# A change to a kernel

A Trainium2 kernel in raw Bass. Each change is traced through the code before it is run; then its result is given, and at the end why.

## The inputs

From the reference program:

~~~python
kernel_name = 'mk_prb_d1_jaxref_r8_3d9be5'
~~~

The reference program's inputs, by name, type and shape:

~~~text
L0_attn_x: float32 [16, 256, 128]
L0_attn_Wq: float32 [8, 8]
L0_attn_Wk: float32 [8, 8]
L0_attn_Wv: float32 [8, 8]
L0_ffn_gate_w: float32 [128, 16]
L0_ffn_gate_b: float32 [16]
L0_ffn_w1: float32 [16, 128, 176]
L0_ffn_b1: float32 [16, 176]
L0_ffn_w3: float32 [16, 128, 176]
L0_ffn_b3: float32 [16, 176]
L0_ffn_w2: float32 [16, 176, 128]
L0_ffn_b2: float32 [16, 128]
L0_ffn_sw1: float32 [128, 352]
L0_ffn_sb1: float32 [352]
L0_ffn_sw3: float32 [128, 352]
L0_ffn_sb3: float32 [352]
L0_ffn_sw2: float32 [352, 128]
L0_ffn_sb2: float32 [128]
~~~

## The kernel

This version passes the check below. Parts that the changes do not touch are left out, as marked.

~~~python
import concourse.bass as bass
from concourse import mybir
from contextlib import ExitStack
ALU = mybir.AluOpType
ACT = mybir.ActivationFunctionType
AX = mybir.AxisListType
F32 = mybir.dt.float32
F32R = mybir.dt.float32r
BF16 = mybir.dt.bfloat16
I32 = mybir.dt.int32
U32 = mybir.dt.uint32
P = 128
C, T = 16, 256
N = C * T
NT = N // P
GT = 4
NG = NT // GT
GW = GT * P
QT = 2 * GT
POOLED = (4, 5)
HT = NT // 2
H, D = 16, 8
NE, F = 16, 176
FH = F // 2
FP = 96
SP3 = 112
F2 = 2 * F
SF = 352
SCH = [(0, 128), (128, 128), (256, 96)]
NB = len(SCH)
NS = (2 * N + NE * (P - 1)) // P
UN = 12
HELD = 4
ROW = P + 16
TOK, CWT = P + 1, P + 2
RS = N // P + 1
ND = NS - 2 * N // P
NSL = NE * RS + ND
NZ = NE + ND
CL, NC = 2, NT // 2
YX = 8
DONE = (HT, HT + 8, HT + 12, HT + 14, NT)
LV = len(DONE) + 1
TAIL = tuple((c, 2) for c in range(0, C - 2, 2)) + ((C - 2, 1), (C - 1, 1))
TAIL_PE = (0, 1)
TAIL_DVE = (2, 3, 4, 5, 6, 7, 8)
TAIL_OUT = (2, 3, 0, 1, 6)
TAIL_SP = (4, 5, 7, 8)
COVER = tuple((2 * t * P + NE * (P - 1)) // P for t in DONE)
FETCH = {59: 0, 61: 1, 63: 2, 65: 3, 74: 4, 76: 5}
LOOPED = 60
NW = 11
KEPT = 4
RAW = 8
WP = P - 1
EARLY = ((2, 3), (5, 6))
EG = 7
G_BANK = (4, 7)
PACE_UP = {0: 4, 1: 5, 4: 6, 14: 8, 18: 9, 20: 10, 23: 11, 25: 12, 27: 13, 42: 16, 43: 17, 48: 18, 49: 19, 54: 20, 56: 21, 58: 22, 59: 23, 62: 24}
PACE_Y = {12: 1, 17: 2, 22: 3, 28: 4, 29: 5, 34: 6, 35: 7, 37: 8}
PACE_W = {21: 1, 24: 2, 26: 3, 31: 4, 40: 5, 44: 6, 50: 7, 53: 8, 57: 9, 60: 10}
PACE_Z = {10: 1, 16: 2, 39: 4, 46: 5, 52: 6}
EPS = 1e-5
BIG = 3.0e38
WQ = NE * F2 // NW
NBIAS = NE * F2
K_ID, K_BLK, K_U, K_ONE = 0, 128, 256, 384
K_REV = 512
K_SLOT = K_REV + NE
K_EOFF = K_SLOT + 1
K_TOK = K_EOFF + NE
K_TOK2 = K_TOK + NT
K_PAD = K_TOK2 + NT
K_FOLD = K_PAD + NZ
K_RND = K_FOLD + P
K_STEP = K_RND + LV * NE
K_GW = K_STEP + LV * NE
K_GB = K_GW + NE
K_SB = K_GB + NE
K_HL = K_SB + 2 * NB
KW = K_HL + NE
WARM = 9
NY = 2 * N + NZ * P
class Chain:
    def __init__(self, eng, sem):
        self.eng, self.sem, self.base, self.n = eng, sem, 0, 0
    def did(self, ins):
        ins.then_inc(self.sem, 1)
        self.n += 1
    def sync(self, ins=None):
        if ins is not None:
            self.did(ins)
        self.eng.wait_ge(self.sem, self.base + self.n)
    def turn(self, start, it, per):
        self.base, self.n = start + it * per, 0
    def after(self, total):
        self.base, self.n = 0, total
def build(nc, d):
    ctx = ExitStack()
    with ctx:
        def sb(name, shape, dt=F32):
            return ctx.enter_context(nc.sbuf_tensor(name, shape, dt))
        def sem(name):
            return ctx.enter_context(nc.semaphore(name))
        xslot = nc.dram_tensor("xslot", (NSL * P, ROW), F32).ap()
        ydram = nc.dram_tensor("ydram", (NY, P), F32).ap()
        vdram = nc.dram_tensor("vdram", (1, C * P), F32).ap()
        bdram = nc.dram_tensor("bdram", (2, NBIAS), F32).ap()
        kc = sb("kc", [P, KW])
        lbf = sb("lbf", [P, P], BF16)
        obf = sb("obf", [P, P], BF16)
        X = sb("X", [P, NT, P])
        XR = sb("XR", [P, NT, ROW])
# ... lines 114 to 145 left out
        cum = sb("cum", [P, 2, NE, HT], BF16)
        gate = sb("gate", [P, 8, NT * NE])
        lg, ex, lg2, m1, m2, eq = (gate[:, k].rearrange("p (t e) -> p t e", e=NE) for k in range(6))
        keep = gate[:, 7, 0:NE * HT].rearrange("p (e t) -> p e t", t=HT)
        Vb = gate[:, 0:4].rearrange("p k w -> p (k w)").rearrange("p (c e) -> p c e", c=C)
        sm = sb("sm", [P, 8, NT])
        se = gate[:, 6, 0:3 * LV * NE].rearrange("p (k w) -> p k w", k=3)
        mxa = sb("mxa", [P, 2 * H])
        ntl = sb("ntl", [P, LV * NE], I32)
        idx = sb("idx", [P, 2, NT], I32)
        ge = gate[0:NS, 5, 0:3 * LV * NE].rearrange("p (k w) -> p k w", k=3)
        sz = sb("sz", [P, LV * NE])
        slf = sb("slf", [NS, 2])
        emi = sb("emi", [2, NS], I32)
        padr = sb("padr", [1, NE], I32)
        sS = sb("sS", [P, 2, NB, GW])
        sG = w13l[:].bitcast(F32)[:, 0:2 * NB * GW].rearrange("p (b c w) -> p b c w", b=2, c=NB)
        vS = sb("vS", [C, P])
        def landing(c, w):
            flat, n = (XR[:].rearrange("p t r -> p (t r)"), c) if c < YX else (xnT, c - YX)
            return flat[:, n * 2 * CL * P:(n + w) * 2 * CL * P].rearrange("p (t k e) -> p t k e", k=2, e=P)
        RX = fw[:, 0:UN * ROW].rearrange("p (u r) -> p u r", r=ROW)
        prod_w = prod[:].rearrange("p b w -> p (b w)")
        sg = prod_w[:, 2 * P:2 * P + 2 * F].rearrange("p (b w) -> p b w", b=2)
        ra = prod_w[:, 2 * P + 2 * F:2 * P + 4 * F].rearrange("p (b w) -> p b w", b=2)
        Wk = fw[:, UN * ROW:UN * ROW + (UN + 4) * P]
        yb = Wk[:, 0:UN * P].rearrange("p (u e) -> p u e", e=P)
        raT = Wk[0:FH + 1, UN * P:(UN + 4) * P].rearrange("p (b w) -> p b w", b=2)
        PS = ctx.enter_context(nc.psum_tensor("PS", [P, 8, 512], F32))
        MX, MX2, R1, R2, SUM, CW1, CW2 = range(7)
        ident = kc[:, K_ID:K_ID + P]
        rev_b = kc[:, K_REV:K_REV + NE].rearrange("p (a e) -> p a e", a=1).to_broadcast([P, HT, NE])
        def over_e(col):
            return col.rearrange("p (t a) -> p t a", a=1).to_broadcast([P, HT, NE])
        l_x = [sem(f"l_x{g}") for g in range(NG)]
        l_kc, l_ws, l_sw, l_s2, l_w13, l_w2, l_b = (sem(n) for n in ("l_kc", "l_ws", "l_sw", "l_s2", "l_w13", "l_w2", "l_b"))
        cd, ca, cp = sem("cd"), sem("ca"), sem("cp")
        k_fz, k_bf, k_wbd, k_mbd, k_bh, k_bl, k_keep, k_warm = (sem(n) for n in ("k_fz", "k_bf", "k_wbd", "k_mbd", "k_bh", "k_bl", "k_keep", "k_warm"))
        d_bst, d_bup, d_fill, d_vs, d_vb = (sem(n) for n in ("d_bst", "d_bup", "d_fill", "d_vs", "d_vb"))
        s_var, s_std, s_rs, s_xn, s_xp, s_tp, s_xt = (sem(n) for n in ("s_var", "s_std", "s_rs", "s_xn", "s_xp", "s_tp", "s_xt"))
        s_gl, s_y, s_pr, s_m2 = (sem(n) for n in ("s_gl", "s_y", "s_pr", "s_m2"))
        s_lg, s_dl, s_ds, s_exg, s_exa, s_v, s_vs = (sem(n) for n in ("s_lg", "s_dl", "s_ds", "s_exg", "s_exa", "s_v", "s_vs"))
        s_cum, s_tot, s_rk, s_em, s_idx, s_cw, s_pad, s_sl, s_slt = (
            sem(n) for n in ("s_cum", "s_tot", "s_rk", "s_em", "s_idx", "s_cw", "s_pad", "s_sl", "s_slt"))
        s_up, s_sg, s_si, s_sm, s_z, s_za = (sem(n) for n in ("s_up", "s_sg", "s_si", "s_sm", "s_z", "s_za"))
        s_at, s_ax = sem("s_at"), sem("s_ax")
        k_s1, k_r1 = (sem(n) for n in ("k_s1", "k_r1"))
        d_sc = [[[sem(f"d_sc{k}{h}{q}") for q in range(2)] for h in range(2)] for k in range(2)]
        d_rx = [sem(f"d_rx{u}") for u in range(UN)]
        d_y = [sem(f"d_y{u}") for u in range(UN)]
        r_tp, r_xh, r_xl, r_up, r_sg, r_a, r_at, r_att, r_dn, r_y = (
            sem(n) for n in ("r_tp", "r_xh", "r_xl", "r_up", "r_sg", "r_a", "r_at", "r_att", "r_dn", "r_y"))
        d_yl = [sem(f"d_yl{i}") for i in range(len(TAIL))]
        d_o = sem("d_o")
        r_f, r_fs = sem("r_f"), sem("r_fs")
        p_gate = sem("p_gate")
        s_w, s_wh, s_wl = sem("s_w"), sem("s_wh"), sem("s_wl")
        s_f1, s_f2 = sem("s_f1"), sem("s_f2")
        x_v = d["x"].rearrange("(c p b) e -> p c (b e)", p=P, b=CL)
        out_v = d["out"].rearrange("(c p b) e -> p c (b e)", p=P, b=CL)
        y_v = ydram[0:2 * N, :].rearrange("(p t k) e -> p t k e", t=NT, k=2)
        xs_v = xslot.rearrange("(s p) r -> s p r", p=P)
        def steps(run, between={}):
            for j in range(-1, NS + 4):
                if j in between:
                    between[j]()
                run(j)
        def has(j):
            return 0 <= j < NS
        block = ctx.enter_context(nc.Block(no_gpsimd_drain=True))
        @block.sync
        def _(sp):
            def load_x(g):
                sp.dma_start(X[:, g * GT:(g + 1) * GT, :].rearrange("p (c b) e -> p c (b e)", b=CL),
                             x_v[:, g * GT // CL:(g + 1) * GT // CL, :]).then_inc(l_x[g], 16)
            for g in range(3):
                load_x(g)
            sp.dma_start(kc[:], d["kc"]).then_inc(l_kc, 16)
            load_x(3)
            sp.dma_start(sw13[:], d["sw13"]).then_inc(l_sw, 16)
# ... lines 226 to 249 left out
            sp.wait_ge(s_cw, 4)
            sp.dma_start(Vb.rearrange("p c e -> p (c e)"), vdram.to_broadcast([P, C * P])).then_inc(d_vb, 16)
            sp.wait_ge(d_bst, 32)
            sp.wait_ge(d_fill, 16 + 16 * NE)
# ... lines 254 to 256 left out
            def scattered(h):
                for k in range(2):
                    for q in range(2):
                        sp.wait_ge(d_sc[k][h][q], 16 * QT)
            held = [sp.alloc_register(f"slot{v}") for v in range(HELD)]
            def load(j, u, used):
                at = slice(j, j + 1) if isinstance(j, int) else bass.ds(j, 1)
                sp.reg_load(held[u % HELD], emi[1:2, at])
                if used is not None:
                    sp.wait_ge(d_y[u], 16 * used)
                sl = sp.snap(held[u % HELD], min_val=0, max_val=NSL - 1)
                sp.dma_start(RX[:, u, :], xs_v[bass.ds(sl, 1)].rearrange("s p r -> p (s r)")).then_inc(d_rx[u], 16)
            sp.wait_ge(s_w, KEPT)
            sp.wait_ge(s_em, 1)
            scattered(0)
            for u in range(UN):
                load(u, u, None)
            scattered(1)
            def fetch(i):
                c, w = TAIL[i]
                sp.dma_start(landing(c, w), y_v[:, c * CL:(c + w) * CL, :, :]).then_inc(d_yl[i], 16)
            with sp.Fori(1, LOOPED // UN) as it:
                for u in range(UN):
                    load(it * UN + u, u, it)
            fetch(FETCH[LOOPED - 1])
            for j in range(LOOPED, NS):
                load(j, j % UN, j // UN)
                if j in FETCH:
                    fetch(FETCH[j])
            for j in range(NS - UN, COVER[2]):
                sp.wait_ge(d_y[j % UN], 16 * (j // UN + 1))
            fetch(6)
            for j in range(COVER[2], COVER[3]):
                sp.wait_ge(d_y[j % UN], 16 * (j // UN + 1))
            fetch(7)
            for j in range(COVER[3], NS):
                sp.wait_ge(d_y[j % UN], 16 * (j // UN + 1))
            fetch(8)
            for i in TAIL_SP:
                c, w = TAIL[i]
                sp.wait_ge(s_f2, TAIL_DVE.index(i) + 1)
                sp.dma_start(out_v[:, c:c + w, :],
                             X[:, c * CL:(c + w) * CL, :].rearrange("p (c b) e -> p c (b e)", b=CL)).then_inc(d_o, 16)
            sp.wait_ge(d_o, 16 * len(TAIL))
        @block.gpsimd
        def _(pool):
            ch = Chain(pool, cp)
            def gate():
                pool.sem_inc(p_gate, 1)
            ch.sync(pool.memset(keep, 1.0))
            pool.memset(keep[:, :, 0:1], 0.0).then_inc(k_keep, 1)
            pool.memset(fz, 0.0).then_inc(k_fz, 1)
            pool.memset(XR[:, :, CWT + 1:ROW], 0.0)
            pool.memset(XR[:, :, P:P + 1], 1.0)
            pool.wait_ge(l_kc, 16)
            pool.tensor_copy(lbf[:], kc[:, K_U:K_U + P])
            pool.tensor_copy(eob[:], kc[0:2, K_HL:K_HL + NE])
            pool.tensor_copy(obf[:], kc[:, K_ONE:K_ONE + P]).then_inc(k_bf, 1)
            pool.wait_ge(k_fz, 1)
            pool.tensor_copy(fz.rearrange("p (s r) -> p s r", r=ROW)[:, :, TOK:TOK + 1].bitcast(I32),
                             kc[:, K_PAD:K_PAD + NZ].bitcast(I32).rearrange("p (s a) -> p s a", a=1)).then_inc(k_fz, 1)
            ch.did(pool.tensor_copy(XR[:, :, TOK:TOK + 1].bitcast(I32),
                                    kc[:, K_TOK:K_TOK + NT].bitcast(I32).rearrange("p (s a) -> p s a", a=1)))
            ch.did(pool.tensor_copy(alt[:, :, 0:1].bitcast(I32),
                                    kc[:, K_TOK2:K_TOK2 + NT].bitcast(I32).rearrange("p (s a) -> p s a", a=1)))
            pool.wait_ge(l_ws, 16)
            pool.tensor_tensor(wbd[:], wbd[:], kc[:, K_BLK:K_BLK + P].rearrange("p (a b) -> p a b", a=1)
                               .to_broadcast([P, 3, P]), ALU.mult).then_inc(k_wbd, 1)
            for g in POOLED:
                pool.wait_ge(s_rs, g // 2 + 1)
                for t in range(g * GT, (g + 1) * GT):
                    ins = pool.tensor_scalar(XR[:, t, 0:P], X[:, t, :], mv[:, t, 0:1], rstd[:, t:t + 1],
                                             ALU.subtract, ALU.mult)
                ins.then_inc(s_xp, 1)
            ch.sync()
            n = 0
            for h in range(2):
                for k in range(2):
                    pool.wait_ge(s_idx, 2 * h + k + 1)
                    pool.wait_ge(s_cw, 2 * h + k + 1)
                    for q in range(2):
                        part = slice(h * HT + q * QT, h * HT + (q + 1) * QT)
                        if k == 1:
                            pool.wait_ge(d_sc[0][h][q], 16 * QT)
                            ch.sync(pool.tensor_copy(XR[:, part, TOK:CWT + 1], alt[:, part, :]))
                        for t in range(part.start, part.stop):
                            if n in PACE_UP:
                                pool.wait_ge(s_up, PACE_UP[n])
                            if n in PACE_Y:
                                pool.wait_ge(s_y, PACE_Y[n])
                            if n in PACE_W:
                                pool.wait_ge(s_w, PACE_W[n])
                            if n in PACE_Z:
                                pool.wait_ge(s_z, PACE_Z[n])
                            pool.indirect_dma_start(xslot, bass.IndirectOffsetOnAxis(ap=idx[:, k, t:t + 1], axis=0),
                                                    XR[:, t, :], None).then_inc(d_sc[k][h][q], 16)
                            n += 1
            def run(j):
                if has(j - 3):
                    v = (j - 3) % UN
                    pool.wait_ge(r_y, j - 2)
                    gate()
                    pool.indirect_dma_start(ydram, bass.IndirectOffsetOnAxis(ap=RX[:, v, TOK:TOK + 1].bitcast(I32), axis=0),
                                            yb[:, v, :], None).then_inc(d_y[v], 16)
            steps(run)
        @block.vector
        def _(dve):
            ch = Chain(dve, cd)
            def stats(g):
                dve.wait_ge(l_x[g], 16)
                for t in range(g * GT, (g + 1) * GT):
                    ins = dve.bn_stats(st[:, t, :], X[:, t, :])
                ch.sync(ins)
                for t in range(g * GT, (g + 1) * GT):
                    ins = dve.bn_aggr(mv[:, t, :], st[:, t, :])
                ins.then_inc(s_var, 1)
            def invert(q):
                dve.wait_ge(s_std, q + 1)
                v = rstd[:, q * QT:(q + 1) * QT]
                dve.reciprocal(v, v).then_inc(s_rs, 1)
            def norm(g):
                dve.wait_ge(s_rs, g // 2 + 1)
                for t in range(g * GT, (g + 1) * GT):
                    ins = dve.tensor_scalar(XR[:, t, 0:P], X[:, t, :], mv[:, t, 0:1], rstd[:, t:t + 1],
                                            ALU.subtract, ALU.mult)
                ins.then_inc(s_xn, 1)
            def half(h):
                return slice(h * HT, (h + 1) * HT)
            def flat(v, h):
                return v[:, half(h)].rearrange("p t e -> p (t e)")
            def first(h):
# ... lines 388 to 390 left out
                ch.sync(dve.tensor_reduce(sm[:, MX, v], at, AX.X, ALU.max))
                dve.tensor_tensor(lg[:, v], at, over_e(sm[:, MX, v]), ALU.subtract).then_inc(s_dl, 1)
                dve.wait_ge(s_dl, h + 1)
                ch.sync(dve.scalar_tensor_tensor(out=eq[:, v], in0=lg[:, v], scalar=0.0, in1=rev_b,
# ... lines 395 to 399 left out
            def second(h):
                v = half(h)
                dve.tensor_reduce(sm[:, MX2, v], lg2[:, v], AX.X, ALU.max).then_inc(s_m2, 1)
                dve.wait_ge(s_m2, h + 1)
                ch.sync(dve.tensor_tensor(eq[:, v], lg2[:, v], over_e(sm[:, MX2, v]), ALU.is_equal))
                ch.sync(dve.tensor_tensor(eq[:, v], eq[:, v], rev_b, ALU.mult))
            def third(h):
                v = half(h)
                ch.sync(dve.tensor_reduce(sm[:, R2, v], eq[:, v], AX.X, ALU.max))
                ch.sync(dve.tensor_tensor(m2[:, v], over_e(sm[:, R2, v]), rev_b, ALU.is_equal))
                ch.sync(dve.tensor_tensor(mbf[:, h], m1[:, v].rearrange("p t e -> p e t"),
                                          m2[:, v].rearrange("p t e -> p e t"), ALU.add))
            def weigh(h):
                v = half(h)
                dve.wait_ge(s_exg, 2 * h + 2)
                ch.sync(dve.tensor_reduce(sm[:, SUM, v], ex[:, v], AX.X, ALU.add))
                dve.reciprocal(XR[:, v, CWT:CWT + 1], sm[:, SUM, v].rearrange("p (t a) -> p t a", a=1)).then_inc(s_cw, 1)
                dve.wait_ge(s_cw, 2 * h + 1)
                dve.tensor_tensor(alt[:, v, 1:2], sm[:, CW2, v].rearrange("p (t a) -> p t a", a=1),
                                  XR[:, v, CWT:CWT + 1], ALU.mult).then_inc(s_cw, 1)
            def rank(h):
                dve.wait_ge(k_keep, 1)
                dve.tensor_tensor_scan(cum[:, h].rearrange("p e t -> p (e t)"), keep.rearrange("p e t -> p (e t)"),
                                       mbf[:, h].rearrange("p e t -> p (e t)"), 0.0, ALU.mult, ALU.add).then_inc(s_cum, 1)
            def index(k, h):
                v = half(h)
                m, r = ((m1, R1), (m2, R2))[k]
                dve.wait_ge(s_rk, h + 1)
                if k:
                    dve.wait_ge(s_idx, 2 * h + k)
                ch.sync(dve.tensor_tensor(eq[:, v], PS[:, 4, h * HT * NE:(h + 1) * HT * NE].rearrange("p (e t) -> p t e", e=NE),
                                          m[:, v], ALU.mult))
                dve.tensor_reduce(idx[:, k, v], eq[:, v], AX.X, ALU.max).then_inc(s_idx, 1)
# ... lines 433 to 458 left out
            norm(7)
            index(1, 0)
            dve.wait_ge(k_bh, 1)
            dve.tensor_tensor(blo[:], braw[:], bhi[:].bitcast(F32), ALU.subtract).then_inc(k_bl, 1)
            def slot_table():
                level, ends, left = (se[:, k, :] for k in range(3))
                lv, lf, size = (v.rearrange("p (k e) -> p k e", e=NE) for v in (level, left, sz[:]))
                slot_no = kc[0:NS, K_SLOT:K_SLOT + 1]
                dve.wait_ge(s_tot, 1)
                dve.tensor_tensor(padr[:], PS[0:1, 4, (LV - 1) * NE:LV * NE], kc[0:1, K_EOFF:K_EOFF + NE], ALU.add).then_inc(s_pad, 1)
                ch.sync(dve.tensor_tensor(ntl[:], PS[:, 4, 0:LV * NE], kc[:, K_RND:K_RND + LV * NE], ALU.add))
                ch.sync(dve.tensor_scalar(ntl[:], ntl[:], 7, None, ALU.arith_shift_right))
                ch.sync(dve.tensor_copy(level, ntl[:]))
                ch.did(dve.tensor_copy(size[:, 0, :], lv[:, 0, :]))
                ch.did(dve.tensor_tensor(size[:, 1:LV, :], lv[:, 1:LV, :], lv[:, 0:LV - 1, :], ALU.subtract))
                ch.sync(dve.tensor_scalar(left, level, -1.0, float(RS), ALU.mult, ALU.add))
                ch.did(dve.tensor_tensor(lf[:, 1:LV, 0:NE - 1], lf[:, 1:LV, 0:NE - 1], lv[:, 0:LV - 1, 1:NE], ALU.add))
                ch.did(dve.scalar_tensor_tensor(out=lf[:, 0:LV - 1, NE - 1], in0=lv[:, 0:LV - 1, 0], scalar=-float(NE * RS),
                                                in1=lf[:, 0:LV - 1, NE - 1], op0=ALU.add, op1=ALU.add))
                ch.sync(dve.tensor_tensor_scan(ends, kc[:, K_ONE:K_ONE + LV * NE], sz[:], 0.0, ALU.mult, ALU.add))
                ch.sync(dve.tensor_tensor(ge[:, 2, :], slot_no.to_broadcast([NS, LV * NE]), ends[0:NS], ALU.is_ge))
                ch.did(dve.tensor_tensor(ge[:, 0, :], ge[:, 2, :], kc[0:NS, K_STEP:K_STEP + LV * NE], ALU.mult))
                ch.sync(dve.tensor_tensor(ge[:, 1, :], ge[:, 2, :], left[0:NS], ALU.mult))
                ch.sync(dve.tensor_reduce(slf[:], ge[:, 0:2, :], AX.X, ALU.add))
                ch.sync(dve.tensor_scalar(slf[:, 0:1], slf[:, 0:1], float(NE - 1), None, ALU.min))
                dve.tensor_tensor(slf[:, 1:2], slf[:, 1:2], slot_no, ALU.add).then_inc(s_sl, 1)
            def slots():
                dve.wait_ge(s_slt, 1)
                dve.tensor_copy(emi[:], PS[0:2, 4, LV * NE:LV * NE + NS]).then_inc(s_em, 1)
            def gated(g, b):
                for c, (_, m) in enumerate(SCH):
                    dve.wait_ge(s_si, g * NB + c + 1)
                    dve.tensor_tensor(sS[0:m, b, c, :], sS[0:m, b, c, :], sG[0:m, b, c, :], ALU.mult).then_inc(s_sm, 1)
            def gated_up(g, c):
                m, k, b = SCH[c][1], (c + g) % 2, g % 2
                dve.wait_ge(s_sg, g * NB + c + 2 * NB + 1)
                dve.scalar_tensor_tensor(out=sS[0:m, b, c, :], in0=PS[0:m, 2 + k, :], scalar=sbc[0:m, c, 1:2],
                                         in1=sS[0:m, b, c, :], op0=ALU.add, op1=ALU.mult).then_inc(s_sm, 1)
            def add_z(g):
                dve.wait_ge(s_z, g + 1)
                v = X[:, g * GT:(g + 1) * GT, :].rearrange("p t e -> p (t e)")
                dve.tensor_tensor(v, PS[:, 5 if g < 2 else 4, :], v, ALU.add).then_inc(s_za, 1)
            def attend(g, z_in):
                for k in range(2):
                    c = g * 2 + k
                    prv = PS[:, 6, c * 2 * H:(c + 1) * 2 * H].rearrange("p (b h) -> p b h", b=2).rearrange(
                        "p b (h a) -> p b h a", a=1).to_broadcast([P, 2, H, D])
                    vbv = Vb[:, c:c + 1, :].rearrange("p a (h e) -> p a h e", h=H).to_broadcast([P, 2, H, D])
                    ins = dve.tensor_tensor(PS[:, 7, k * 2 * P:(k + 1) * 2 * P].rearrange("p (b h e) -> p b h e", b=2, h=H),
                                            prv, vbv, ALU.mult)
                ins.then_inc(s_at, 1)
                dve.wait_ge(s_at, g + 1)
                if z_in:
                    dve.wait_ge(s_za, g + 1)
                v = X[:, g * GT:(g + 1) * GT, :].rearrange("p t e -> p (t e)")
                dve.tensor_tensor(v, PS[:, 7, :], v, ALU.add).then_inc(s_ax, 1)
                dve.wait_ge(s_ax, g + 1)
            def score(g):
                dve.wait_ge(s_y, g + 1)
                if g >= 2:
                    ch.sync()
                dve.tensor_tensor(prod[:, g % 2, :].rearrange("p (t e) -> p t e", t=GT),
                                  PS[:, 6 + g % 2, :].rearrange("p (t e) -> p t e", t=GT),
                                  XR[:, g * GT:(g + 1) * GT, 0:P], ALU.mult).then_inc(s_pr, 1)
            def tally(g):
                dve.wait_ge(s_pr, g + 1)
                ch.did(dve.tensor_reduce(sc[:, g * GT * H:(g + 1) * GT * H],
                                         prod[:, g % 2, :].rearrange("p (r d) -> p r d", d=D), AX.X, ALU.add))
            def split(q):
                dve.wait_ge(s_wh, q + 1)
                cols = slice(q * WQ, (q + 1) * WQ)
                dve.tensor_tensor(w13l[0:WP, cols], PS[0:WP, 5, 0:WQ], w13h[0:WP, cols].bitcast(F32), ALU.subtract).then_inc(s_wl, 1)
            def shift_scores():
                ch.sync()
                sc_v = sc[:].rearrange("p (c r) -> p c r", c=C)
                ch.sync(dve.tensor_reduce(mxa[:], sc_v.rearrange("p c r -> p r c"), AX.X, ALU.max))
                dve.tensor_tensor(sd[:], sc_v, mxa[:].rearrange("p (a r) -> p a r", a=1).to_broadcast([P, C, 2 * H]),
                                  ALU.subtract).then_inc(s_ds, 1)
            def shares():
                dve.wait_ge(s_exa, 1)
                ch.sync(dve.tensor_reduce(mxa[:], pr[:].rearrange("p c r -> p r c"), AX.X, ALU.add))
                ch.sync(dve.reciprocal(mxa[:], mxa[:]))
                ch.sync(dve.tensor_tensor(PS[:, 6, :].rearrange("p (c r) -> p c r", c=C), pr[:],
                                          mxa[:].rearrange("p (a r) -> p a r", a=1).to_broadcast([P, C, 2 * H]), ALU.mult))
                dve.wait_ge(d_vb, 16)
# ... lines 544 to 552 left out
            rank(1)
            add_z(1)
            score(0)
            index(0, 1)
            index(1, 1)
            tally(0)
            gated_up(2, 2)
            split(0)
            gated_up(3, 0)
            score(1)
            tally(1)
            gated_up(3, 1)
            split(1)
            score(2)
            slot_table()
            gated_up(3, 2)
            split(2)
            score(3)
            slots()
            tally(2)
            score(4)
            tally(3)
            tally(4)
            split(3)
            add_z(2)
            gated_up(4, 0)
            gated_up(4, 1)
            score(5)
            score(6)
            tally(5)
            gated_up(4, 2)
            tally(6)
            score(7)
            tally(7)
            shift_scores()
            split(4)
            add_z(3)
            shares()
            gated_up(5, 0)
            gated_up(5, 1)
            split(5)
            add_z(4)
            attend(0, True)
            gated_up(5, 2)
            attend(1, True)
            split(6)
            gated_up(6, 0)
# ... lines 600 to 607 left out
            gated_up(7, 0)
            attend(5, True)
            gated_up(7, 1)
            split(9)
            dve.wait_ge(s_w, RAW)
            dve.memset(Wk[64:96, UN * P:(UN + 4) * P], 1.0).then_inc(k_r1, 1)
            gated_up(7, 2)
            attend(6, False)
            split(10)
            def run(j):
                if has(j + 1):
                    b = (j + 1) % 2
                    dve.wait_ge(r_xh, j + 2)
                    dve.tensor_tensor(rxl[:, b, :], PS[:, b, 0:P], rxh[:, b, :].bitcast(F32), ALU.subtract).then_inc(r_xl, 1)
                if has(j):
                    b = j % 2
                    dve.wait_ge(r_sg, j + 1)
                    dve.tensor_tensor(ra[:, b, :], sg[:, b, :], PS[:, 2 + b, F:F2], ALU.mult).then_inc(r_a, 1)
                if has(j - 2):
                    b, v = j % 2, (j - 2) % UN
                    dve.wait_ge(r_dn, j - 1)
                    dve.tensor_scalar(yb[:, v, :], PS[:, 6 + b, 0:P], RX[:, v, CWT:CWT + 1], None, ALU.mult).then_inc(r_y, 1)
            def dense_six():
                attend(7, False)
                add_z(6)
            steps(run, {0: dense_six, 1: lambda: add_z(7)})
            for n, i in enumerate(TAIL_DVE):
                c, w = TAIL[i]
                o = X[:, c * CL:(c + w) * CL, :]
                dve.wait_ge(d_yl[i], 16)
                dve.tensor_tensor(o, landing(c, w)[:, :, 0, :], o, ALU.add).then_inc(s_f1, 1)
                dve.wait_ge(s_f1, n + 1)
                dve.tensor_tensor(o, o, landing(c, w)[:, :, 1, :], ALU.add).then_inc(s_f2, 1)
        @block.scalar
        def _(act):
            def early(n):
                g, c = n // NB, n % NB
                m = SCH[c][1]
                act.wait_ge(s_up, n + 1)
                act.activation(sS[0:m, g, c, :], PS[0:m, EARLY[n % 2][0], :], ACT.Identity, bias=sbc[0:m, c, 0:1]).then_inc(s_sg, 1)
                act.activation(sG[0:m, g, c, :], PS[0:m, EARLY[n % 2][1], :], ACT.Identity, bias=sbc[0:m, c, 1:2]).then_inc(s_sg, 1)
            def silus(g):
                for c, (_, m) in enumerate(SCH):
                    act.wait_ge(s_sg, 2 * (g * NB + c) + 2)
                    act.activation(sS[0:m, g, c, :], sS[0:m, g, c, :], ACT.Silu).then_inc(s_si, 1)
            def shifted_exp(h):
                act.wait_ge(s_dl, h + 1)
                v = slice(h * HT, (h + 1) * HT)
                act.activation(ex[:, v, :].rearrange("p t e -> p (t e)"), lg[:, v, :].rearrange("p t e -> p (t e)"), ACT.Exp).then_inc(s_exg, 1)
            def deviation(q):
                act.wait_ge(s_var, 2 * q + 2)
                act.activation(rstd[:, q * QT:(q + 1) * QT], mv[:, q * QT:(q + 1) * QT, 1], ACT.Sqrt,
                               bias=eps[:, 0:1]).then_inc(s_std, 1)
            def copies(g):
                act.wait_ge(s_tp, g + 1)
                for k in range(2):
                    act.activation(xnT[:, g * GW + k * T:g * GW + (k + 1) * T], PS[:, g % 2, k * T:(k + 1) * T],
                                   ACT.Copy, accum_out=xsum[:, 2 * g + k:2 * g + k + 1]).then_inc(s_xt, 1)
            def second_exp(h):
                act.wait_ge(s_m2, h + 1)
                act.activation(sm[:, CW2, h * HT:(h + 1) * HT], sm[:, MX2, h * HT:(h + 1) * HT], ACT.Exp).then_inc(s_exg, 1)
            def gates(g, c):
                m, b = SCH[c][1], g % 2
                k = (c + g) % 2
                act.wait_ge(s_up, g * NB + c + 1)
                act.activation(sS[0:m, b, c, :], PS[0:m, k, :], ACT.Silu, bias=sbc[0:m, c, 0:1]).then_inc(s_sg, 1)
            def high(q):
                act.wait_ge(s_w, q + 1)
                act.activation(w13h[0:WP, q * WQ:(q + 1) * WQ], PS[0:WP, 5, 0:WQ], ACT.Copy).then_inc(s_wh, 1)
            act.wait_ge(k_warm, 1)
            act.activation(eps[:, 1:2], eps[:, 0:1], ACT.Sqrt)
# ... lines 679 to 696 left out
            act.wait_ge(l_b, 16)
            act.activation(bhi[:], braw[:], ACT.Copy).then_inc(k_bh, 1)
            silus(0)
            copies(6)
            copies(7)
            early(5)
            act.wait_ge(k_mbd, 1)
            act.activation(mbd[:], PS[:, 0, 0:P], ACT.Copy).then_inc(k_mbd, 1)
            act.wait_ge(s_v, 1)
            act.activation(vS[:], PS[0:C, 1, 0:P], ACT.Copy).then_inc(s_vs, 1)
            silus(1)
            shifted_exp(1)
# ... lines 709 to 746 left out
            high(10)
            def run(j):
                if has(j + 1):
                    b = (j + 1) % 2
                    act.wait_ge(r_tp, j + 2)
                    act.activation(rxh[:, b, :], PS[:, b, 0:P], ACT.Copy).then_inc(r_xh, 1)
                if has(j):
                    b = j % 2
                    act.wait_ge(r_up, j + 1)
                    act.activation(sg[:, b, :], PS[:, 2 + b, 0:F], ACT.Silu).then_inc(r_sg, 1)
                if has(j - 1):
                    b = (j - 1) % 2
                    act.wait_ge(r_at, j)
                    act.activation(raT[0:FH, b, :], PS[0:FH, 5 - b, 0:2 * P], ACT.Copy).then_inc(r_att, 1)
            act.wait_ge(k_r1, 1)
            steps(run)
            for i in TAIL_OUT:
                c, w = TAIL[i]
                if i in TAIL_PE:
                    n = TAIL_PE.index(i)
                    act.wait_ge(r_f, n + 1)
                    act.activation(X[:, c * CL:(c + w) * CL, :].rearrange("p t e -> p (t e)"), PS[:, n, :], ACT.Copy).then_inc(r_fs, 1)
                    act.wait_ge(r_fs, n + 1)
                else:
                    act.wait_ge(s_f2, TAIL_DVE.index(i) + 1)
                act.dma_start(out_v[:, c:c + w, :],
                              X[:, c * CL:(c + w) * CL, :].rearrange("p (c b) e -> p c (b e)", b=CL)).then_inc(d_o, 16)
        @block.tensor
        def _(pe):
            def turn(g):
                if g in POOLED:
                    pe.wait_ge(s_xp, POOLED.index(g) + 1)
                else:
                    pe.wait_ge(s_xn, g + 1 - sum(o < g for o in POOLED))
                if g >= 2:
                    pe.wait_ge(s_xt, 2 * g - 2)
                for t in range(GT):
                    ins = pe.transpose(PS[:, g % 2, t * P:(t + 1) * P], XR[:, g * GT + t, 0:P], ident)
                ins.then_inc(s_tp, 1)
            def bias(h):
                pe.matmul(PS[:, G_BANK[h], 0:HT * NE].rearrange("p (t e) -> p t e", e=NE), kc[0:1, K_ONE:K_ONE + P],
                          gb.rearrange("p (a e) -> p a e", a=1).to_broadcast([1, HT, NE]), start=True, stop=False)
            def logits(g):
                pe.wait_ge(s_xt, 2 * g + 2)
                for t in range(g * GT, (g + 1) * GT):
                    k = t % HT
                    ins = pe.matmul(PS[:, G_BANK[t // HT], k * NE:(k + 1) * NE], xnT[:, t * P:(t + 1) * P], gw, start=False, stop=(k == HT - 1))
                ins.then_inc(s_gl, 1)
            def rank(h):
                at = PS[:, 4, h * HT * NE:(h + 1) * HT * NE].rearrange("p (e t) -> p e t", e=NE)
                pe.wait_ge(k_bf, 1)
                pe.wait_ge(s_cum, h + 1)
                pe.matmul(at, lbf[:], mbf[:, h], start=True, stop=False)
                pe.matmul(at, obf[0:2, :], eob[:].rearrange("p (e a) -> p e a", a=1).to_broadcast([2, NE, HT]), start=False, stop=False)
                if h:
                    pe.matmul(at, obf[:], cum[:, 0, :, HT - 1:HT].to_broadcast([P, NE, HT]), start=False, stop=False)
                pe.matmul(at, obf[:], cum[:, h], start=False, stop=True).then_inc(s_rk, 1)
            def project(g):
                if g >= 2:
                    pe.wait_ge(s_pr, g - 1)
                for t in range(GT):
                    tile = g * GT + t
                    ins = pe.matmul(PS[:, 6 + g % 2, t * P:(t + 1) * P], xnT[:, tile * P:(tile + 1) * P], mbd[:],
                                    start=True, stop=True)
                ins.then_inc(s_y, 1)
            def up(g, c):
                f, m = SCH[c]
                k = (c + g) % 2
                if g == 2 and c < 2:
                    pe.wait_ge(s_sg, 4 * NB - 2)
                else:
                    pe.wait_ge(s_sm, g * NB + c - 1)
                xv = xnT[:, g * GW:(g + 1) * GW]
                pe.matmul(PS[0:m, k, :], sw1[:, f:f + m], xv, start=True, stop=True)
                pe.matmul(PS[0:m, 2 + k, :], sw3[:, f:f + m], xv, start=True, stop=True).then_inc(s_up, 1)
            def fold(q):
                if q:
                    pe.wait_ge(s_wl, q)
                else:
                    pe.wait_ge(l_w13, 16)
                    pe.wait_ge(s_za, 2)
                pe.matmul(PS[:, 5, 0:WQ], kc[:, K_FOLD:K_FOLD + P], w13[:, q * WQ:(q + 1) * WQ],
                          start=True, stop=True).then_inc(s_w, 1)
            def early(n):
                f, m = SCH[n % NB]
                if n >= 2:
                    pe.wait_ge(s_sg, 2 * n - 2)
                xv = xnT[:, (n // NB) * GW:(n // NB + 1) * GW]
                pe.matmul(PS[0:m, EARLY[n % 2][0], :], sw1[:, f:f + m], xv, start=True, stop=True)
                pe.matmul(PS[0:m, EARLY[n % 2][1], :], sw3[:, f:f + m], xv, start=True, stop=True).then_inc(s_up, 1)
            def down(g):
                b = g % 2
                pe.wait_ge(s_sm, g * NB + NB)
                if g == 2:
                    pe.wait_ge(s_em, 1)
                elif g:
                    pe.wait_ge(s_za, g)
                for t in range(GT):
                    zt = PS[:, 5 if g < 2 else 4, t * P:(t + 1) * P]
                    for c, (_, m) in enumerate(SCH):
                        k = m + (c == NB - 1)
                        ins = pe.matmul(zt, sS[0:k, b, c, t * P:(t + 1) * P], sw2[0:k, c, :], start=(c == 0), stop=(c == NB - 1))
                ins.then_inc(s_z, 1)
# ... lines 850 to 880 left out
            pe.wait_ge(s_xt, 2 * NG)
            pe.matmul(PS[:, 0, 0:P], wbd[:, 0, :], wbd[:, 1, :], start=True, stop=True).then_inc(k_mbd, 1)
            pe.matmul(PS[0:C, 1, 0:P], xsum[:], wbd[:, 2, :], start=True, stop=True).then_inc(s_v, 1)
            pe.wait_ge(s_sg, 4 * NB)
            pe.wait_ge(k_s1, 1)
# ... lines 886 to 913 left out
            pe.wait_ge(s_sl, 1)
            pe.matmul(PS[0:2, 4, LV * NE:LV * NE + NS], slf[:], ident[0:NS, 0:NS], start=True, stop=True).then_inc(s_slt, 1)
            project(4)
            up(4, 1)
# ... lines 918 to 944 left out
            def read_expert(j, u):
                at = slice(j, j + 1) if isinstance(j, int) else bass.ds(j, 1)
                pe.reg_load(held[u % HELD], emi[0:1, at])
            def expert(u):
                return pe.snap(held[u % HELD], min_val=0, max_val=NE - 1)
            def run(j):
                if has(j + 1):
                    b, v = (j + 1) % 2, (j + 1) % UN
                    if j == 0:
                        pe.wait_ge(s_sm, NG * NB)
                    pe.wait_ge(d_rx[v], 16 * ((j + 1) // UN + 1))
                    pe.transpose(PS[:, b, 0:P], RX[:, v, 1:P + 1], ident).then_inc(r_tp, 1)
                if has(j):
                    b = j % 2
                    e = expert(j)
                    if j == 0:
                        pe.wait_ge(s_wl, NW)
                        pe.wait_ge(d_bup, 32)
                        pe.wait_ge(l_w2, 16)
                    pe.wait_ge(r_xl, j + 1)
                    for k, (x, w) in enumerate(((rxh, w13h), (rxl, w13h), (rxh, w13l))):
                        ins = pe.matmul(PS[:, 2 + b, 0:F2], x[:, b, :], w[:, bass.ds(e * F2, F2)], start=(k == 0), stop=(k == 2))
                    ins.then_inc(r_up, 1)
                    if has(j + 1):
                        read_expert(j + 1, j + 1)
                if has(j - 1):
                    b = (j - 1) % 2
                    pe.wait_ge(r_a, j)
                    if j == 2:
                        pe.wait_ge(s_za, NG)
                    pe.transpose(PS[0:FH, 5 - b, 0:P], ra[:, b, 0:FH], ident)
                    pe.transpose(PS[0:FH, 5 - b, P:2 * P], ra[:, b, FH:F], ident).then_inc(r_at, 1)
                if has(j - 2):
                    b = j % 2
                    e = expert(j - 2)
                    if j == 2:
                        pe.wait_ge(s_ax, NG)
                    pe.wait_ge(r_att, j - 1)
                    if not has(j - 1):
                        pe.wait_ge(r_y, j - 3)
                    for k in range(2):
                        n = FH + 1 - k
                        ins = pe.matmul(PS[:, 6 + b, 0:P], raT[0:n, b, k * P:(k + 1) * P],
                                        w2[0:n, bass.ds(e * 2 * P + k * P, P)], start=(k == 0), stop=(k == 1))
                    ins.then_inc(r_dn, 1)
            read_expert(0, 0)
            steps(run, {0: lambda: down(6), 1: lambda: down(7)})
            pe.wait_ge(r_xl, NS)
            for n, i in enumerate(TAIL_PE):
                c, w = TAIL[i]
                pe.wait_ge(d_yl[i], 16)
                at = PS[:, n, :].rearrange("p (t e) -> p t e", e=P)
                pe.matmul(at, ident, X[:, c * CL:(c + w) * CL, :], start=True, stop=False)
                pe.matmul(at, ident, landing(c, w)[:, :, 0, :], start=False, stop=False)
                pe.matmul(at, ident, landing(c, w)[:, :, 1, :], start=False, stop=True).then_inc(r_f, 1)
def constants():
    import numpy as np
    k = np.zeros((P, KW), np.float32)
    i, j = np.arange(P)[:, None], np.arange(P)[None, :]
    k[:, K_ID:K_ID + P] = i == j
    k[:, K_BLK:K_BLK + P] = i // D == j // D
    k[:, K_U:K_U + P] = -1.0 * (i >= j)
    k[:, K_ONE:K_ONE + P] = 1
    k[:, K_REV:K_REV + NE] = NE - np.arange(NE)
    k[:, K_SLOT] = np.arange(P)
    k[:, K_EOFF:K_EOFF + NE] = np.arange(NE) * (RS * P)
    kb = k.view(np.int32)
    kb[:, K_TOK:K_TOK + NT] = (i * NT + np.arange(NT)[None, :]) * 2
    kb[:, K_TOK2:K_TOK2 + NT] = kb[:, K_TOK:K_TOK + NT] + 1
    kb[:, K_PAD:K_PAD + NZ] = 2 * N + np.arange(NZ)[None, :] * P + i
    k[:, K_RND + NE:K_RND + LV * NE] = P - 1
    k[:, K_STEP:K_STEP + LV * NE] = 1
    k[0, K_HL:K_HL + NE] = np.arange(NE) * (RS // 32 * 32 * P)
    k[1, K_HL:K_HL + NE] = np.arange(NE) * (RS % 32 * P)
    k[:, K_STEP + NE - 1:K_STEP + (LV - 1) * NE:NE] = 1 - NE
    kf = k[:, K_FOLD:K_FOLD + P]
    kf[np.arange(1, P), np.arange(P - 1)] = 1
    kf[0, 0:P - 1] = -1
    return k
def arrays_of(inp):
    import numpy as np
    a = {n: np.asarray(v) for n, v in inp.items()}
    f = "L0_ffn_"
    w13 = np.concatenate([a[f + "w1"], a[f + "w3"]], axis=2)
    b13 = np.concatenate([a[f + "b1"], a[f + "b3"]], axis=1)
    w2 = np.zeros((FP, NE, 2, P), np.float32)
    w2[0:FH] = a[f + "w2"].reshape(NE, 2, FH, P).transpose(2, 0, 1, 3)
    w2[FH, :, 0] = a[f + "b2"]
    kc = constants()
    kc[:, K_GW:K_GW + NE] = a[f + "gate_w"]
    kc[:, K_GB:K_GB + NE] = a[f + "gate_b"]
    for c, (at, m) in enumerate(SCH):
        for k, n in enumerate(("sb1", "sb3")):
            v = a[f + n][at:at + m]
            kc[0:len(v), K_SB + 2 * c + k] = v
    sw2 = np.zeros((256 + SP3, P), np.float32)
    sw2[0:SF] = a[f + "sw2"]
    sw2[SF] = a[f + "sb2"]
    r = {
        "x": a["L0_attn_x"].reshape(N, P),
        "kc": kc,
        "wqk": np.concatenate([np.tile(a["L0_attn_Wq"], (H, H)), np.tile(a["L0_attn_Wk"], (H, H)),
                               np.tile(a["L0_attn_Wv"].T, (H, H))], axis=1),
# ... lines 1048 to 1053 left out
def program(nc, arrays):
    d = {n: nc.dram_tensor(f"in_{n}", v.shape, mybir.dt.from_np(v.dtype), kind="ExternalInput").ap()
         for n, v in arrays.items()}
    d["out"] = nc.dram_tensor("out_0", (N, P), F32, kind="ExternalOutput").ap()
    build(nc, d)
def kernel(**inputs):
    import concourse.bacc as bacc
    from concourse.bass_utils import run_bass_kernel_spmd
    arrays = arrays_of(inputs)
    nc = bacc.Bacc("TRN2", target_bir_lowering=False, num_devices=1)
    program(nc, arrays)
    r = run_bass_kernel_spmd(nc, [{f"in_{n}": v for n, v in arrays.items()}], core_ids=[0])
    return r.results[0]["out_0"].reshape(C, T, P)
~~~

## The check

Each version is built for the chip and then run in the instruction-level simulator with its race detector on. The run must end, and the outputs must be finite and agree with the reference within bounds. A version can fail by a data race, a semaphore race, a deadlock, NaN or inf, wrong values, a read of memory that it has not written, or a refusal by the build. The simulator fills memory that was never written with NaN and refuses most reads of bytes that still belong to an earlier tile. The race detector takes semaphore waits and drains, with what follows from them, as order. Queue order serves between TensorE's matmuls and transposes, except in the row-tile case below; on another engine it does not order a compute instruction's write after an earlier compute instruction's read, whatever the distance. It also counts as data races, when nothing orders them, two engines on one PSUM bank and 32-partition quadrant, reads included; two matmuls from different row tiles of one tiling mode into one bank and quadrant; and two Pool instructions in which different Q7 cores both read or both write the same 16 partitions, the cores being counted from each operand's start partition. A wait on an engine's compute instruction covers its earlier compute instructions. Most reads of SBUF or PSUM bytes last written under another tensor's name are refused, padding included.

## Change 1, to the kernel above

~~~diff
--- before.py
+++ after.py
@@ -42,12 +42,13 @@
 DONE = (HT, HT + 8, HT + 12, HT + 14, NT)
 LV = len(DONE) + 1
 TAIL = tuple((c, 2) for c in range(0, C - 2, 2)) + ((C - 2, 1), (C - 1, 1))
-TAIL_PE = (0, 1)
-TAIL_DVE = (2, 3, 4, 5, 6, 7, 8)
-TAIL_OUT = (2, 3, 0, 1, 6)
-TAIL_SP = (4, 5, 7, 8)
+LOOP_ADDS = (0, 1, 2, 3, 4)
+TAIL_PE = 5
+TAIL_DVE = (6, 7, 8)
+ADD_AT = (58, 59, 61, 62, 64, 65, 67, 68, 70, 71, 73, 74, 76, 77, 79, 80, 81, 81, 82, 82)
 COVER = tuple((2 * t * P + NE * (P - 1)) // P for t in DONE)
 FETCH = {59: 0, 61: 1, 63: 2, 65: 3, 74: 4, 76: 5}
+FINAL = {6: 3, 7: 4, 8: 5}
 LOOPED = 60
 NW = 11
 KEPT = 4
@@ -78,7 +79,9 @@
 K_GB = K_GW + NE
 K_SB = K_GB + NE
 K_HL = K_SB + 2 * NB
-KW = K_HL + NE
+K_FIN = K_HL + NE
+K_FINB = K_FIN + UN
+KW = K_FINB + UN
 WARM = 9
 NY = 2 * N + NZ * P
 class Chain:
@@ -158,6 +161,8 @@
         slf = sb("slf", [NS, 2])
         emi = sb("emi", [2, NS], I32)
         padr = sb("padr", [1, NE], I32)
+        fin = sb("fin", [1, len(FINAL) * UN], I32)
+        finf = sb("finf", [1, len(FINAL) * UN])
         sS = sb("sS", [P, 2, NB, GW])
         sG = w13l[:].bitcast(F32)[:, 0:2 * NB * GW].rearrange("p (b c w) -> p b c w", b=2, c=NB)
         vS = sb("vS", [C, P])
@@ -198,6 +203,7 @@
         d_yl = [sem(f"d_yl{i}") for i in range(len(TAIL))]
         d_o = sem("d_o")
         r_f, r_fs = sem("r_f"), sem("r_fs")
+        s_fin, s_l1, s_l2 = sem("s_fin"), sem("s_l1"), sem("s_l2")
         p_gate = sem("p_gate")
         s_w, s_wh, s_wl = sem("s_w"), sem("s_wh"), sem("s_wl")
         s_f1, s_f2 = sem("s_f1"), sem("s_f2")
@@ -271,6 +277,13 @@
             scattered(0)
             for u in range(UN):
                 load(u, u, None)
+            sp.wait_ge(s_fin, 1)
+            last = {}
+            for n, i in enumerate(FINAL):
+                last[i] = {}
+                for j in range(NS - UN, COVER[FINAL[i] - 1]):
+                    k = n * UN + j - (NS - UN)
+                    last[i][j] = sp.value_load(fin[0:1, k:k + 1], min_val=16 * (j // UN), max_val=16 * (j // UN + 1))
             scattered(1)
             def fetch(i):
                 c, w = TAIL[i]
@@ -283,16 +296,23 @@
                 load(j, j % UN, j // UN)
                 if j in FETCH:
                     fetch(FETCH[j])
-            for j in range(NS - UN, COVER[2]):
-                sp.wait_ge(d_y[j % UN], 16 * (j // UN + 1))
+            def landed(i):
+                for j in range(NS - UN, COVER[FINAL[i] - 1]):
+                    sp.wait_ge(d_y[j % UN], last[i][j])
+            def store_added(i):
+                c, w = TAIL[i]
+                sp.wait_ge(s_l2, 2 * LOOP_ADDS.index(i) + 2)
+                sp.dma_start(out_v[:, c:c + w, :],
+                             X[:, c * CL:(c + w) * CL, :].rearrange("p (c b) e -> p c (b e)", b=CL)).then_inc(d_o, 16)
+            landed(6)
             fetch(6)
-            for j in range(COVER[2], COVER[3]):
-                sp.wait_ge(d_y[j % UN], 16 * (j // UN + 1))
+            landed(7)
             fetch(7)
-            for j in range(COVER[3], NS):
-                sp.wait_ge(d_y[j % UN], 16 * (j // UN + 1))
+            landed(8)
             fetch(8)
-            for i in TAIL_SP:
+            for i in LOOP_ADDS:
+                store_added(i)
+            for i in (7, 8):
                 c, w = TAIL[i]
                 sp.wait_ge(s_f2, TAIL_DVE.index(i) + 1)
                 sp.dma_start(out_v[:, c:c + w, :],
@@ -482,6 +502,14 @@
                 ch.sync(dve.tensor_reduce(slf[:], ge[:, 0:2, :], AX.X, ALU.add))
                 ch.sync(dve.tensor_scalar(slf[:, 0:1], slf[:, 0:1], float(NE - 1), None, ALU.min))
                 dve.tensor_tensor(slf[:, 1:2], slf[:, 1:2], slot_no, ALU.add).then_inc(s_sl, 1)
+            def final_waits():
+                reach = se[0:1, 1, :].rearrange("p (k e) -> p k e", e=NE)[:, LV - len(FINAL):LV, NE - 1:NE].to_broadcast([1, len(FINAL), UN])
+                at = kc[0:1, K_FIN:K_FIN + UN].rearrange("p (a j) -> p a j", a=1).to_broadcast([1, len(FINAL), UN])
+                base = kc[0:1, K_FINB:K_FINB + UN].rearrange("p (a j) -> p a j", a=1).to_broadcast([1, len(FINAL), UN])
+                ch.sync(dve.tensor_tensor(finf[:].rearrange("p (k j) -> p k j", j=UN), reach, at, ALU.is_gt))
+                dve.scalar_tensor_tensor(out=fin[:].rearrange("p (k j) -> p k j", j=UN),
+                                         in0=finf[:].rearrange("p (k j) -> p k j", j=UN), scalar=16.0, in1=base,
+                                         op0=ALU.mult, op1=ALU.add).then_inc(s_fin, 1)
             def slots():
                 dve.wait_ge(s_slt, 1)
                 dve.tensor_copy(emi[:], PS[0:2, 4, LV * NE:LV * NE + NS]).then_inc(s_em, 1)
@@ -569,6 +597,7 @@
             split(2)
             score(3)
             slots()
+            final_waits()
             tally(2)
             score(4)
             tally(3)
@@ -630,7 +659,25 @@
             def dense_six():
                 attend(7, False)
                 add_z(6)
-            steps(run, {0: dense_six, 1: lambda: add_z(7)})
+            def add_rows(n):
+                i, b, k = LOOP_ADDS[n // 4], n // 2 % 2, n % 2
+                c, w = TAIL[i]
+                o = X[:, (c + b) * CL:(c + b + 1) * CL, :]
+                rows = landing(c, w)[:, b * CL:(b + 1) * CL, k, :]
+                if k:
+                    dve.wait_ge(s_l1, n // 2 + 1)
+                else:
+                    dve.wait_ge(d_yl[i], 16)
+                dve.tensor_tensor(o, rows, o, ALU.add).then_inc(s_l2 if k else s_l1, 1)
+            for j in range(-1, NS + 4):
+                if j == 0:
+                    dense_six()
+                if j == 1:
+                    add_z(7)
+                run(j)
+                for n, at in enumerate(ADD_AT):
+                    if at == j:
+                        add_rows(n)
             for n, i in enumerate(TAIL_DVE):
                 c, w = TAIL[i]
                 o = X[:, c * CL:(c + w) * CL, :]
@@ -760,17 +807,16 @@
                     act.activation(raT[0:FH, b, :], PS[0:FH, 5 - b, 0:2 * P], ACT.Copy).then_inc(r_att, 1)
             act.wait_ge(k_r1, 1)
             steps(run)
-            for i in TAIL_OUT:
-                c, w = TAIL[i]
-                if i in TAIL_PE:
-                    n = TAIL_PE.index(i)
-                    act.wait_ge(r_f, n + 1)
-                    act.activation(X[:, c * CL:(c + w) * CL, :].rearrange("p t e -> p (t e)"), PS[:, n, :], ACT.Copy).then_inc(r_fs, 1)
-                    act.wait_ge(r_fs, n + 1)
-                else:
-                    act.wait_ge(s_f2, TAIL_DVE.index(i) + 1)
-                act.dma_start(out_v[:, c:c + w, :],
-                              X[:, c * CL:(c + w) * CL, :].rearrange("p (c b) e -> p c (b e)", b=CL)).then_inc(d_o, 16)
+            c, w = TAIL[TAIL_PE]
+            act.wait_ge(r_f, 1)
+            act.activation(X[:, c * CL:(c + w) * CL, :].rearrange("p t e -> p (t e)"), PS[:, 0, :], ACT.Copy).then_inc(r_fs, 1)
+            act.wait_ge(r_fs, 1)
+            act.dma_start(out_v[:, c:c + w, :],
+                          X[:, c * CL:(c + w) * CL, :].rearrange("p (c b) e -> p c (b e)", b=CL)).then_inc(d_o, 16)
+            c, w = TAIL[TAIL_DVE[0]]
+            act.wait_ge(s_f2, 1)
+            act.dma_start(out_v[:, c:c + w, :],
+                          X[:, c * CL:(c + w) * CL, :].rearrange("p (c b) e -> p c (b e)", b=CL)).then_inc(d_o, 16)
         @block.tensor
         def _(pe):
             def turn(g):
@@ -990,13 +1036,12 @@
             read_expert(0, 0)
             steps(run, {0: lambda: down(6), 1: lambda: down(7)})
             pe.wait_ge(r_xl, NS)
-            for n, i in enumerate(TAIL_PE):
-                c, w = TAIL[i]
-                pe.wait_ge(d_yl[i], 16)
-                at = PS[:, n, :].rearrange("p (t e) -> p t e", e=P)
-                pe.matmul(at, ident, X[:, c * CL:(c + w) * CL, :], start=True, stop=False)
-                pe.matmul(at, ident, landing(c, w)[:, :, 0, :], start=False, stop=False)
-                pe.matmul(at, ident, landing(c, w)[:, :, 1, :], start=False, stop=True).then_inc(r_f, 1)
+            c, w = TAIL[TAIL_PE]
+            pe.wait_ge(d_yl[TAIL_PE], 16)
+            at = PS[:, 0, :].rearrange("p (t e) -> p t e", e=P)
+            pe.matmul(at, ident, X[:, c * CL:(c + w) * CL, :], start=True, stop=False)
+            pe.matmul(at, ident, landing(c, w)[:, :, 0, :], start=False, stop=False)
+            pe.matmul(at, ident, landing(c, w)[:, :, 1, :], start=False, stop=True).then_inc(r_f, 1)
 def constants():
     import numpy as np
     k = np.zeros((P, KW), np.float32)
@@ -1017,6 +1062,8 @@
     k[0, K_HL:K_HL + NE] = np.arange(NE) * (RS // 32 * 32 * P)
     k[1, K_HL:K_HL + NE] = np.arange(NE) * (RS % 32 * P)
     k[:, K_STEP + NE - 1:K_STEP + (LV - 1) * NE:NE] = 1 - NE
+    k[0, K_FIN:K_FIN + UN] = np.arange(NS - UN, NS)
+    k[0, K_FINB:K_FINB + UN] = np.arange(NS - UN, NS) // UN * 16
     kf = k[:, K_FOLD:K_FOLD + P]
     kf[np.arange(1, P), np.arange(P - 1)] = 1
     kf[0, 0:P - 1] = -1
~~~

### Trace

**Step 1. Hunks in order.**
- Constants: `LOOP_ADDS` (0-4), `TAIL_PE` = 5, `TAIL_DVE` = (6, 7, 8), `ADD_AT`, `FINAL`. The old `TAIL_OUT` and `TAIL_SP` go.
- `kc` gains `K_FIN` and `K_FINB`, 24 columns.
- New SBUF tensors `fin` (I32) and `finf` (F32), each [1, 36].
- New semaphores `s_fin`, `s_l1`, `s_l2`.
- SP: waits `s_fin`, then 24 `value_load`s from `fin`.
- SP tail: `landed(i)` uses register values on `d_y`; stores 0-4 wait on `s_l2`, stores 7 and 8 on `s_f2`.
- DVE: `final_waits` defined, and called after `slots()`.
- DVE: `add_rows` at the `ADD_AT` trips, on `X`, `XR` and `xnT`.
- ACT tail: stores 5 and 6.
- PE tail: one group for tail 5 in bank 0.
- `constants()`: row 0 of the new columns.

**Step 2. Sizes.** NS = 10224 // 128 = 79, UN = 12, LV = 6. `COVER` = 2t + 15 gives (47, 63, 71, 75, 79). `TAIL` has nine entries: 0-6 of width 2 at c = 0..12, then (14, 1) and (15, 1). The new SBUF columns and tensors hold 96 + 144 + 144 = 384 bytes per partition. The total cannot be formed, since lines 114-145 are left out. Visible semaphores come to about 131, far below 256.

**Step 3. Does `final_waits` read valid data?** `reach` is `se[0:1, 1, :]`, which is `ends` in `gate[:, 6]`. It is written by the `tensor_tensor_scan` under `ch.sync`. Who writes slot 6 of `gate` after that? `lg` to `eq` are slots 0-5, `ge` is slot 5, `keep` is slot 7 and `Vb` is 0-3. No printed line touches it. The view [1, 6, 16][:, 3:6, 15:16] broadcasts to [1, 3, 12], as do `at` and `base`. `finf` is written under `ch.sync` and then read. All operands start at partition 0 in SBUF, so the two-input quadrant hazard is absent. The int32 output is a small exact number. `kc` was already read by DVE in `slot_table`.

**Step 4. Are the values right?** `fin` = 16·(ends[level][15] > j) + 16·(j // 12).
- j = 67: base 80, needed value 96.
- j = 71: base 80.
- j = 72: base 96, needed 112.
- j = 78: base 96, needed 112.

The index `n * UN + j - 67` matches the (k j) layout. The declared bounds 16·(j // UN) and 16·(j // UN + 1) hold.

Level 0 has rounding 0 and levels 1-5 round up, so level k belongs to `DONE[k-1]`. `FINAL[6]` = 3 gives DONE = 28, and tail 6 is tiles 24-27. Tail 7 is tiles 28-29 with level 4 (30). Tail 8 is tiles 30-31 with level 5 (32). Slots are ordered by level through `slot_no >= ends`, so j ≥ ends[level 3] holds only rows from tile 28 on. The skipped slot is not needed.

What of j < 67? `load(78)` waits for slot 66, and each `load(j)` for slot j − 12, so all are landed.

**Step 5. Can `d_y` waits be met by the wrong increments?** Take j = 67, value 80, semaphore `d_y[7]`: slots 7, 19, 31, 43, 55 make 80. Slot 67's scatter depends on its load, which itself waited for 80. Its increments cannot stand in for slot 55. The value 96 needs all 16 from slot 67. No semaphore race arises there.

**Step 6. Unused slots.** If ends[5][15] is 72, slots 72-78 are no longer awaited by anyone. They write padding rows ≥ 2N from `K_PAD`, outside `y_v[0:2N]`. Is there a later reader or a clear of those semaphores? None is printed. The leftover is an in-flight DMA at the end, which the printed lines do not turn into a fault; it stays a small doubt.

Slots with real rows still in flight while `fetch(6)` reads `ydram` write tokens of later tiles, just as `fetch(0)` runs beside later scatters; the rows are disjoint by address.

**Step 7. SP placement and registers.** SP waits `s_fin` after the first 12 loads. DVE reaches `final_waits` directly after `slots()`, which made `s_em`, and it waits only on its own chain. No cycle. A register wait value already occurs in `load(it * UN + u, u, it)`. There are 24 values live across the `Fori` besides the four `held`. The Trainium skill does not say how many registers a sequencer has; a build refusal is an open risk only.

**Step 8. `add_rows` by hand.** `ADD_AT` has 20 entries for 5 tails × 4; the loop runs −1 to 82, so all fire.
- n = 0, j = 58: i = 0, b = 0, k = 0, waits `d_yl[0]`, adds to X tiles 0-1, `s_l1` = 1.
- n = 1, j = 59: waits `s_l1` ≥ 1, adds k = 1, `s_l2` = 1.
- n = 10, j = 73: i = 2, b = 1, k = 0, tiles 10-11, `s_l1` = 6; n = 11 waits 6.
- n = 19, j = 82: i = 4, b = 1, k = 1, waits `s_l1` ≥ 10, `s_l2` = 10.

Stores wait 2, 4, 6, 8, 10. Shapes: `rows` is [P, 2, P], and so is `o`.

**Step 9. Deadlock by the new DVE waits?** `fetch(0)` follows `load(59)`, which waits for slot 47, whose `r_y` comes in run(49); DVE waits after run(58). `fetch(1)` follows `load(61)`, needing slot 49, awaited after run 64. `fetch(3)` needs slot 53, awaited at 76. `fetch(4)` follows `load(74)`, needing slot 62 (`r_y` in run 64), awaited at 81. Every producer lies earlier. No cycle.

**Step 10. Is X ordered before the adds?** `add_z(7)` wrote X on the same DVE without a direct wait. By run(58) DVE has waited `r_dn`, which follows `r_att`, `r_at`, `r_a`, and that `r_a` is a later DVE instruction. The chain covers `add_z` and `attend`. The k = 1 add is ordered by `s_l1`.

**Step 11. PE tail.** `pe.wait_ge(r_xl, NS)` covers both readers of bank 0 (`r_xl` waits `r_xh`). Tail 5's landing lies in `xnT`, not `XR` as before. Could `xnT` be float32r and clash with `ident`? SP already issues the fetch from F32 `ydram` into it, and an HWDGE DMA may not cast, so it must be F32. X tiles 20-23 have their last DVE write covered by `r_xl`. ACT writes them after `r_f`.

**Step 12. Tail counts.** `TAIL_DVE.index(7)` = 1 and of 8 = 2, so SP waits 2 and 3; ACT waits `s_f2` ≥ 1 for tail 6. Stores: SP 5 + 2, ACT 2, nine in all, matching `16 * len(TAIL)`. The removed waits on `s_f2` for tails 2-5 are replaced by `s_l2` or `r_fs`.

**Step 13. Weighing.** No certain fault was met. The riskiest access is `fetch(6)` under data-dependent waits, closed by the level ordering in `fin` and by `load(78)`. Remaining doubts are SP registers, unseen SBUF space and unawaited padding scatters. The forecast is that the version should pass.

Verdict before the run: it passes the check (chance of passing: 80 in 100).

### Result

The version failed with a semaphore race.

~~~text
SemaphoreRace: The program ends on core 0 but no engine of the core is ordered after these semaphore increments. Wait for each on core 0 before the program ends (a plain Pool drain also waits for Pool's own DMAs):
  semaphore $188 d_y0: Pool (I-1592) (incremented it to 112)
  semaphore $189 d_y1: Pool (I-1597) (incremented it to 112)
  semaphore $190 d_y2: Pool (I-1602) (incremented it to 112)
  semaphore $191 d_y3: Pool (I-1607) (incremented it to 112)
  semaphore $192 d_y4: Pool (I-1612) (incremented it to 112)
  semaphore $193 d_y5: Pool (I-1617) (incremented it to 112)
  semaphore $194 d_y6: Pool (I-1622) (incremented it to 112)
~~~

## Trying a fix

Step 6 found it and passed it as a small doubt: `d_y0` to `d_y6` at 112 are slots 72 to 78, which no wait counts. SP must wait for every last-lap scatter before ending, slots 67 to 71 included, because `fin` may skip those for other inputs.

~~~diff
--- before.py
+++ after.py
@@ -318,4 +318,6 @@
                 sp.dma_start(out_v[:, c:c + w, :],
                              X[:, c * CL:(c + w) * CL, :].rearrange("p (c b) e -> p c (b e)", b=CL)).then_inc(d_o, 16)
+            for j in range(NS - UN, NS):
+                sp.wait_ge(d_y[j % UN], 16 * (j // UN + 1))
             sp.wait_ge(d_o, 16 * len(TAIL))
         @block.gpsimd
~~~

The twelve constant waits name the final count of every `d_y`, 96 for slots 67 to 71 and 112 for 72 to 78, so SP ends ordered after all scatters. They follow the fetches and stores, leaving the early fetches of the change intact, and Pool's scatters need nothing that SP issues later, so no cycle arises. No space or register is added. A fault hidden behind this end-of-program report remains possible but seems unlikely. Chance of passing: 90 in 100.

The patched version passed the check.

The run confirms that the fault is gone and that the build takes the registers of the 24 `value_load`s; the patched version was not run on a chip. The twelve waits cure it for any `fin`, though waits for slots that `landed(8)` already covered are redundant. The fetches keep their early start; SP's end gives up its freedom from padding scatters. The try's word that SP must wait is stricter than the message, which asks only that some engine of the core be ordered after the increments and names a plain Pool drain as a way that covers Pool's own DMAs.

## Why change 1 failed

The message gives the rule: some engine must be ordered after each of these DMA increments before the program ends. Full waits up to `NS` did that before.

On a chip the unfinished scatters write padding rows that no printed line reads, so this output would likely survive. The skill's DMA page requires a DMA semaphore to be 0 at first use; whether a late increment spoils a following run was not run.

The trace in hindsight. Step 6 reached the place, then asked only for a later reader or a clear. It assumed that a DMA in flight at the end is acceptable.

The printed code showed before the run that nothing visible would cover these scatters: `no_gpsimd_drain=True`, a last SP wait on `d_o` alone, and removed loops that had waited for every slot up to `NS`. Step 5 looked at whether wrong increments could meet a wait, but not at increments that no wait covers, which is why it found no semaphore race. Step 12 counted `d_o` to nine stores and never did the same for `d_y`.

Step 2's count of 131 semaphores recounts correctly, but `d_y0` is the 89th and carries number 188. Numbering thus likely starts at 100 and ends at 230, so "far below 256" overstated the room. Step 7's doubt over registers is settled by the patched version, which keeps those loads and passes.

To carry over. When a change weakens or removes waits on semaphores that DMAs raise, list the last increment of each one and find what orders some engine of the core after it before the program ends, a wait or, for Pool's own DMAs, a plain Pool drain, even if nothing reads the data. A wait value computed from data must be tried at its lowest value too.
